# Softmax row-sum reciprocal moved from VectorE to GpSimd, with a new constant tile and its count

A Trainium2 kernel in raw Bass, reviewed for correctness before it was run.

## The reference

~~~python
import numpy as np
import jax
import jax.numpy as jnp
def _softmax(x, axis=-1):
    return jax.nn.softmax(x, axis=axis)
def _gelu(x):
    return jax.nn.gelu(x, approximate=True)
def _silu(x):
    return jax.nn.silu(x)
def _sigmoid(x):
    return jax.nn.sigmoid(x)
def _layernorm(x, axis=-1, eps=1e-05):
    m = jnp.mean(x, axis=axis, keepdims=True)
    v = jnp.var(x, axis=axis, keepdims=True)
    return (x - m) / jnp.sqrt(v + eps)
def _scatter_add(tgt, idx, src, axis=0):
    return tgt.at[idx].add(src)
def _segment_sum(src, seg, n):
    return jax.ops.segment_sum(src, seg, n)
kernel_name = 'mk_flamingo_gated_d1_seqx_r4_055dad'
def setup_inputs(seed: int=0):
    np.random.seed(seed)
    _w = jnp.asarray
    def _rec_inputs():
        import jax
        import jax.numpy as jnp
        _rk = jax.random.key(seed)
        x = -0.0002928 + 1 * jax.random.normal(jax.random.fold_in(_rk, 1), (8, 512, 256), jnp.float32)
        _lenS = 512 - jax.random.randint(jax.random.fold_in(_rk, 7), (8,), 0, max(1, 512 // 4) + 1, jnp.int32)
        _lenS2 = 1024 - jax.random.randint(jax.random.fold_in(_rk, 8), (8,), 0, max(1, 1024 // 4) + 1, jnp.int32)
        _ctx_1024P = jax.random.normal(jax.random.fold_in(_rk, 11), (8, 16, 256), jnp.float32)
        _ctx_1024c = jax.random.dirichlet(jax.random.fold_in(_rk, 511), 0.3 * jnp.ones((16,), jnp.float32), (8, 1024))
        _ctx_1024t = jnp.einsum('bsk,bkd->bsd', _ctx_1024c, _ctx_1024P)
        _ctx_1024t = _ctx_1024t * jax.lax.rsqrt(jnp.mean(jnp.square(_ctx_1024t)) + 1e-12) * 0.953939
        ctx_1024 = -1.52775e-05 + 0.999936 * (_ctx_1024t + 0.3 * jax.random.normal(jax.random.fold_in(_rk, 611), (8, 1024, 256), jnp.float32))
        _g = jax.random.normal(jax.random.fold_in(_rk, 9001), (2, 1), jnp.float32)
        _g = jnp.sign(_g) * jnp.maximum(jnp.abs(_g), 1.0) + (_g == 0) * 1.0
        g_xattn = _g[0]
        g_ffn = _g[1]
        return (x, ctx_1024, g_xattn, g_ffn)
    x, ctx_1024, g_xattn, g_ffn = _rec_inputs()
    def _L0_xattn_setup():
        import jax, jax.numpy as jnp
        import numpy as np
        DIM = 256
        NUM_HEADS = 8
        HEAD_DIM = 64
        INNER = NUM_HEADS * HEAD_DIM
        key = jax.random.key(seed)
        ks = jax.random.split(key, 7)
        B, N, M = (8, 128, 1024)
        x = jax.random.normal(ks[0], (B, N, DIM), dtype=jnp.float32)
        context = jax.random.normal(ks[1], (B, M, DIM), dtype=jnp.float32)
        s_in = 1.0 / np.sqrt(DIM)
        s_inner = 1.0 / np.sqrt(INNER)
        Wq = jax.random.normal(ks[2], (DIM, INNER), dtype=jnp.float32) * s_in
        Wk = jax.random.normal(ks[3], (DIM, INNER), dtype=jnp.float32) * s_in
        Wv = jax.random.normal(ks[4], (DIM, INNER), dtype=jnp.float32) * s_in
        Wo = jax.random.normal(ks[5], (INNER, DIM), dtype=jnp.float32) * s_inner
        bo = jax.random.normal(ks[6], (DIM,), dtype=jnp.float32) * 0.01
        return {'x': x, 'context': context, 'Wq': Wq, 'Wk': Wk, 'Wv': Wv, 'Wo': Wo, 'bo': bo}
    _L0_xattn_all = _L0_xattn_setup()
    _L0_xattn_in = {k: v for k, v in _L0_xattn_all.items() if k in ('Wq', 'Wk', 'Wv', 'Wo', 'bo')}
    del _L0_xattn_all
    def _L0_ffn_setup():
        import jax, jax.numpy as jnp
        import numpy as np
        import math
        DMODEL = 256
        DFF = 1024
        NUM_EXPERTS = 8
        TOPK = 2
        CAP_FACTOR = 1.25
        EPS = 1.1920929e-07
        def _trunc_normal(key, shape, fan_in, scale=1.0):
            std = scale * (1.0 / fan_in) ** 0.5
            return jax.random.truncated_normal(key, -2.0, 2.0, shape, jnp.float32) * std
        key = jax.random.key(seed)
        ks = jax.random.split(key, 5)
        return {'x': jax.random.normal(ks[0], (2, 512, DMODEL), jnp.float32), 'router_weight': _trunc_normal(ks[1], (NUM_EXPERTS, DMODEL), DMODEL), 'ff_pre_act_weight': _trunc_normal(ks[2], (NUM_EXPERTS, DFF, DMODEL), DMODEL), 'gate_weight': _trunc_normal(ks[3], (NUM_EXPERTS, DFF, DMODEL), DMODEL), 'ff_post_act_weight': _trunc_normal(ks[4], (NUM_EXPERTS, DMODEL, DFF), DFF)}
    _L0_ffn_all = _L0_ffn_setup()
    _L0_ffn_in = {k: v for k, v in _L0_ffn_all.items() if k in ('router_weight', 'ff_pre_act_weight', 'gate_weight', 'ff_post_act_weight')}
    del _L0_ffn_all
    return {'x': x, 'ctx_1024': ctx_1024, 'g_xattn': g_xattn, 'g_ffn': g_ffn, 'L0_xattn_Wq': _L0_xattn_in['Wq'], 'L0_xattn_Wk': _L0_xattn_in['Wk'], 'L0_xattn_Wv': _L0_xattn_in['Wv'], 'L0_xattn_Wo': _L0_xattn_in['Wo'], 'L0_xattn_bo': _L0_xattn_in['bo'], 'L0_ffn_router_weight': _L0_ffn_in['router_weight'], 'L0_ffn_ff_pre_act_weight': _L0_ffn_in['ff_pre_act_weight'], 'L0_ffn_gate_weight': _L0_ffn_in['gate_weight'], 'L0_ffn_ff_post_act_weight': _L0_ffn_in['ff_post_act_weight']}
def reference(x, ctx_1024, g_xattn, g_ffn, L0_xattn_Wq, L0_xattn_Wk, L0_xattn_Wv, L0_xattn_Wo, L0_xattn_bo, L0_ffn_router_weight, L0_ffn_ff_pre_act_weight, L0_ffn_gate_weight, L0_ffn_ff_post_act_weight):
    import jax
    import jax.numpy as jnp
    def _L0_xattn_ref(x, context, Wq, Wk, Wv, Wo, bo):
        import jax, jax.numpy as jnp
        import numpy as np
        DIM = 256
        NUM_HEADS = 8
        HEAD_DIM = 64
        INNER = NUM_HEADS * HEAD_DIM
        B, N, _ = x.shape
        M = context.shape[1]
        scale = HEAD_DIM ** (-0.5)
        q = (x @ Wq).reshape(B, N, NUM_HEADS, HEAD_DIM).transpose(0, 2, 1, 3)
        k = (context @ Wk).reshape(B, M, NUM_HEADS, HEAD_DIM).transpose(0, 2, 1, 3)
        v = (context @ Wv).reshape(B, M, NUM_HEADS, HEAD_DIM).transpose(0, 2, 1, 3)
        attn = jax.nn.softmax(jnp.einsum('bhnd,bhmd->bhnm', q, k) * scale, axis=-1)
        out = jnp.einsum('bhnm,bhmd->bhnd', attn, v)
        out = out.transpose(0, 2, 1, 3).reshape(B, N, INNER)
        return out @ Wo + bo
    def _L0_ffn_ref(x, router_weight, ff_pre_act_weight, gate_weight, ff_post_act_weight):
        import jax, jax.numpy as jnp
        import numpy as np
        import math
        DMODEL = 256
        DFF = 1024
        NUM_EXPERTS = 8
        TOPK = 2
        CAP_FACTOR = 1.25
        EPS = 1.1920929e-07
        def _trunc_normal(key, shape, fan_in, scale=1.0):
            std = scale * (1.0 / fan_in) ** 0.5
            return jax.random.truncated_normal(key, -2.0, 2.0, shape, jnp.float32) * std
        orig_shape = x.shape
        h = x.reshape(-1, DMODEL)
        T = h.shape[0]
        logits = jnp.einsum('th,eh->te', h, router_weight)
        probs = jax.nn.softmax(logits.astype(jnp.float32), axis=-1)
        topk_probs, selected = jax.lax.top_k(probs, TOPK)
        topk_probs = topk_probs / jnp.maximum(topk_probs.sum(-1, keepdims=True), EPS)
        flat_tokens = jnp.repeat(jnp.arange(T), TOPK)
        flat_experts = selected.reshape(-1)
        flat_weights = topk_probs.reshape(-1)
        A = T * TOPK
        capacity = max(1, math.ceil(CAP_FACTOR * A / NUM_EXPERTS))
        weight_order = jnp.argsort(-flat_weights, stable=True)
        grouped_order = jnp.argsort(flat_experts[weight_order], stable=True)
        sort_order = weight_order[grouped_order]
        se = flat_experts[sort_order]
        st = flat_tokens[sort_order]
        sw = flat_weights[sort_order]
        counts = jnp.bincount(se, length=NUM_EXPERTS)
        offsets = jnp.cumsum(counts) - counts
        slot = jnp.arange(A) - offsets[se]
        keep = slot < capacity
        sw = jnp.where(keep, sw, 0.0)
        token_wsum = jnp.zeros(T, jnp.float32).at[st].add(sw)
        kept_w = sw / jnp.maximum(token_wsum[st], EPS)
        FC = NUM_EXPERTS * capacity
        dispatch = jnp.where(keep, se * capacity + slot, FC)
        expert_inputs = jnp.zeros((FC + 1, DMODEL), x.dtype).at[dispatch].set(h[st])
        expert_inputs = expert_inputs[:FC].reshape(NUM_EXPERTS, capacity, DMODEL)
        pre = jnp.einsum('ech,edh->ecd', expert_inputs, ff_pre_act_weight)
        gate = jnp.einsum('ech,edh->ecd', expert_inputs, gate_weight)
        expert_out = jnp.einsum('ecd,ehd->ech', pre * jax.nn.silu(gate), ff_post_act_weight)
        eo_flat = jnp.concatenate([expert_out.reshape(FC, DMODEL), jnp.zeros((1, DMODEL), x.dtype)], axis=0)
        updates = eo_flat[dispatch] * kept_w.astype(x.dtype)[:, None]
        out = jnp.zeros((T, DMODEL), x.dtype).at[st].add(updates)
        return out.reshape(orig_shape)
    x = x + jnp.tanh(g_xattn[0]) * _L0_xattn_ref(_layernorm(x, axis=-1), ctx_1024, L0_xattn_Wq, L0_xattn_Wk, L0_xattn_Wv, L0_xattn_Wo, L0_xattn_bo)
    x = x + jnp.tanh(g_ffn[0]) * _L0_ffn_ref(_layernorm(x, axis=-1), L0_ffn_router_weight, L0_ffn_ff_pre_act_weight, L0_ffn_gate_weight, L0_ffn_ff_post_act_weight)
    return x
_drawn_inputs = setup_inputs
def setup_inputs(seed=0):
    import zlib
    import numpy as np
    out = dict(_drawn_inputs(seed))
    spreads = {}
    factors = {'L0_xattn_bo': 3.243}
    for name, (base, spread) in spreads.items():
        noise = np.random.default_rng([zlib.crc32(name.encode()), seed]).standard_normal(out[name].shape)
        drawn = base * np.exp(spread * noise) if base else spread * noise
        out[name] = jnp.asarray(drawn.astype(out[name].dtype))
    for name, factor in factors.items():
        out[name] = (out[name] * factor).astype(out[name].dtype)
    return out
~~~

## The kernel before

This version passed the check below.

Parts that the change does not touch are left out, as marked.

~~~python
from contextlib import ExitStack
import concourse.bass as bass
from concourse import mybir
from concourse.bass import ds
F32 = mybir.dt.float32
F32R = mybir.dt.float32r
BF16 = mybir.dt.bfloat16
I32 = mybir.dt.int32
U32 = mybir.dt.uint32
ALU = mybir.AluOpType
ACT = mybir.ActivationFunctionType
AX = mybir.AxisListType
P = 128
B, N, D = 8, 512, 256
M = 1024
H, DH = 8, 64
INNER = H * DH
T = B * N
KC = D // P
QT = N // P
KT = M // P
UNITS = H * QT
PAIRS = H // 2
SCALE = DH ** -0.5
LN_EPS = 1e-5
E = 8
GROUPS = P // E
GT = T // GROUPS
FF = 1024
FC = FF // P
EPS = 1.1920929e-07
CAPACITY = (T * 2 * 5 + 4 * E - 1) // (4 * E)
WEIGHT_BITS = 30
CHUNK = 256
ST = CHUNK // P
WIDE = 384
WT = WIDE // P
LEAST_BLOCKS = 7
LEAST_CHUNKS = 4
EARLY = 3
LEAST_MORE = 2
MOST_CHUNKS = 2 * T // CHUNK + LEAST_CHUNKS * E
MOST_BLOCKS = ST * MOST_CHUNKS
PAD = LEAST_CHUNKS * CHUNK
PIECE = 512
PIECES = 3 * KC * FF // PIECE
PER_WEIGHT = PIECES // 3
BEHIND = 3
ROWS = T + PAD
ONCE = [[[p] for p in range(h * PIECES // 2, (h + 1) * PIECES // 2)] for h in range(2)]
TWICE = [[2 * n, 2 * n + 1] for n in range(PIECES // 2)]
FILL_A = 24
WIDE_PIECES = [[0, 1], [2, 3], [4, 5], [6, 7], [8, 9], [10], [11]]
LAG = 4
TABLED = 23
RW = D + 4
JOBS = {
# ... lines 58 to 82 left out
START_JOBS = [("x", 0, 0), ("x", 1, 0), ("k", 0, 0), ("q", 0, 0), ("k", 0, 1)]
FIRST_VALUES = {0: [("v", 0, 0), ("v", 0, 1)], 1: [("v", 0, 2)], 2: [("v", 0, 3)]}
FIRST_JOBS = {
    0: [("w", 1, 0), ("k", 1, 0)],
    2: [("w", 1, 1)],
    3: [("k", 1, 1)],
    4: [("w", 1, 2), ("q", 1, 0)],
    6: [("w", 1, 3)],
    7: [("k", 2, 0)],
    8: [("v", 1, 0)],
    9: [("v", 1, 1)],
    10: [("q", 2, 0)],
    12: [("k", 2, 1)],
    13: [("h", 0, 0)],
    14: [("v", 1, 2)],
    16: [("w", 0, 0), ("k", 3, 0)],
    17: [("v", 1, 3), ("w", 0, 1)],
    18: [("h", 1, 0)],
    19: [("l", 0, 0)],
    20: [("w", 0, 2), ("k", 3, 1), ("q", 3, 0)],
    22: [("x", 0, 0)],
    23: [("w", 0, 3), ("x", 1, 0)],
    24: [("v", 0, 0), ("k", 0, 0)],
    26: [("k", 0, 1)],
    27: [("v", 0, 1), ("r", 0, 0)],
    28: [("v", 0, 2), ("q", 0, 0)],
    30: [("v", 0, 3)],
}
FIRST_EARLY = {0: 2, 2: 2, 4: 1, 8: 2, 12: 2, 14: 1, 16: 1, 18: 1, 22: 1, 24: 1, 28: 1, 30: 1}
LN_STEPS = 6
GATE_STEPS = 27
RANK_STEPS = 5
CONSTS = 16
NEXT_FROM = 22
SLOT_OF = {job: u for u, jobs in JOBS.items() for job in jobs}
END_STEPS = 27
LAST_STEPS_OF = {("k", 3, 0): 17, ("k", 3, 1): 18, ("r", 0, 0): 25}
END_JOBS = {0: [("w", 1, 0)], 2: [("w", 1, 1)], 4: [("w", 1, 2)], 6: [("w", 1, 3)],
            12: [("h", 0, 0)], 14: [("h", 1, 0)], 16: [("l", 0, 0)], 22: [("r", 0, 0)]}
LAST_JOBS = {u: [job for job in JOBS.get(u, []) if job not in LAST_STEPS_OF] +
             [job for job, at_step in LAST_STEPS_OF.items() if at_step == u] for u in range(UNITS)}
LAST_HIGHS = {23: 0, 25: 1, 27: 2, 29: 3}
END_HIGHS = {3: 4, 4: 5}
FIRST_LOWS = [0, 2, 4, 6, 1, 3, 5, 7, 8, 9]
SECOND_LOWS = [10, 11]
LOWS_AHEAD = 5
LAST_EARLY = {24: 2, 26: 2, 28: 2, 30: 2, UNITS - 1: 2}
class Body:
    def __init__(self, b, prev, own, nxt, offset, before, table=JOBS):
        self.b, self.prev, self.own, self.nxt, self.before = b, prev, own, nxt, before
        self.offset = offset
        self.steps, place = [], offset
        for u in range(UNITS if own else END_STEPS if prev else len(START_JOBS)):
            mine = []
            if not own and not prev:
                self.steps.append([(START_JOBS[u], place)])
                place += 1
                continue
            if not prev:
                mine += FIRST_VALUES.get(u, [])
            if u % 4 in (1, 2) and (prev if u < 5 else own):
                mine.append(("o", ((u - 5) // 4 * 2 + u % 4 - 1) % (2 * H), 0))
            for job in table.get(u, []):
                if job[0] in "hlr" or job[:2] == ("w", 1):
# ... lines 147 to 158 left out
        self.early = {job: c for step in self.steps[:NEXT_FROM] for job, c in step
                      if not prev and own and job[:2] == ("v", 0)}
    def results(self, u):
        if u > 0:
# ... lines 163 to 174 left out
RING = Body(1, True, True, True, 0, None).end
START = Body(-1, False, False, True, RING, None)
FIRST = Body(0, False, True, True, START.end - RING, START, FIRST_JOBS)
MIDDLE = Body(1, True, True, True, FIRST.end - RING, None)
MIDDLE.before = MIDDLE
LAST = Body(B - 1, True, True, False, MIDDLE.end - RING, MIDDLE, LAST_JOBS)
END = Body(B, True, False, False, LAST.end - RING, LAST, END_JOBS)
# ... lines 182 to 184 left out
def until(eng, sem, value):
    if not isinstance(value, int) or value > 0:
        eng.wait_ge(sem, value)
def build(nc, x, ctx_t, g_attn, g_ffn, wq, wk, wv, wo, bo, rw_t, w1_t, wg_t, w2_t, out):
    lists = nc.dram_tensor("lists", (E * ROWS, RW), F32, kind="Internal").ap()
    pads = nc.dram_tensor("pads", (N, RW), F32, kind="Internal").ap()
    weights_of = nc.dram_tensor("weights_of", (E * T + PAD, 1), F32, kind="Internal").ap()
    with ExitStack() as ctx:
        def sem(name):
            return ctx.enter_context(nc.semaphore(name))
        def tile(where, name, shape, dt=F32):
            return where.enter_context(nc.sbuf_tensor(name, shape, dt))
# ... lines 197 to 217 left out
        q_h = tile(attn, "q_h", [P, 2, N], F32R)
        q_l = tile(attn, "q_l", [P, 2, N], F32R)
        ot_h = tile(attn, "ot_h", [P, 2, N], F32R)
        ot_l = tile(attn, "ot_l", [P, 2, N], F32R)
        ctx_raw = tile(attn, "ctx_raw", [P, KC, M // 2])
        h_flat = ctx_raw[:, :, :].rearrange("p c m -> p (c m)")
        h_t = h_flat.rearrange("p (q c t) -> p q c t", c=KC, t=P)
        x_in = tile(attn, "x_in", [P, QT, D])
        x_sum = tile(attn, "x_sum", [P, QT, D])
        rows = tile(attn, "rows", [P, QT, RW])
        bias_o = tile(attn, "bias_o", [P, D])
        rw = tile(attn, "rw", [P, KC, E])
        ctx_h = tile(attn, "ctx_h", [P, KC, M], F32R)
        ctx_l = tile(attn, "ctx_l", [P, KC, M], F32R)
        xt_h = tile(attn, "xt_h", [P, KC, N], F32R)
        xt_l = tile(attn, "xt_l", [P, KC, N], F32R)
        v_hl = tile(attn, "v_hl", [P, 2, KT, 2, 4, DH], F32R)
        probs = tile(attn, "probs", [P, 4, M])
        pt_h = tile(attn, "pt_h", [P, 2, KT, 2 * P], F32R)
        pt_l = tile(attn, "pt_l", [P, 2, KT, 2 * P], F32R)
        tile(attn, "spare", [P, 4, N])
        neg_max = tile(attn, "neg_max", [P, 4])
        row_sum = tile(attn, "row_sum", [P, 4])
        row_rec = tile(attn, "row_rec", [P, 4])
        earlier = tile(attn, "earlier", [P, P], BF16)
        ones = tile(attn, "ones", [P, P], BF16)
        chosen = tile(attn, "chosen", [P, QT, E], BF16)
        stats = tile(attn, "stats", [P, 2, QT, 6])
        mean_var = tile(attn, "mean_var", [P, 2, QT, 2])
        norm = tile(attn, "norm", [P, 2, 6, QT])
        minus_half = tile(attn, "minus_half", [P, QT])
        rev = tile(attn, "rev", [P, E])
        token = tile(attn, "token", [P, QT])
        gate = tile(attn, "gate", [P, 8, QT, E])
        gate1 = tile(attn, "gate1", [P, 8, QT])
        quotient = tile(attn, "quotient", [P, 3, 2, QT])
        oh = tile(attn, "oh", [P, 2, QT, E])
        oh_x = tile(attn, "oh_x", [P, 2, QT, E])
        row_f = tile(attn, "row_f", [P, 2, QT])
        list_row = tile(attn, "list_row", [P, 2, QT], U32)
        attn.close()
        first = ExitStack()
        w_first = [tile(first, f"{n}_first", [P, KC * FF]) for n in ("w1", "wg", "w2")]
        first.close()
        moe = ExitStack()
        def weight(name, dt=F32R):
            return tile(moe, name, [P, KC * FF], dt)
        w1_l0, wg_l0, w2_l0 = (weight(n) for n in ("w1_l0", "wg_l0", "w2_l0"))
        w1_h1, wg_h1 = (weight(n) for n in ("w1_h1", "wg_h1"))
        w1_raw, wg_raw = (weight(n, F32) for n in ("w1_raw", "wg_raw"))
        et_h = tile(moe, "et_h", [P, KC, WIDE], F32R)
        et_l = tile(moe, "et_l", [P, KC, WIDE], F32R)
        silu = tile(moe, "silu", [P, WIDE])
        tile(moe, "rest_of_q_l", [P, P])
        w2_raw = weight("w2_raw", F32)
        tile(moe, "kept_h_t", [P, KC, M // 2])
        e_rows = tile(moe, "e_rows", [P, WT, RW])
        early_weight = tile(moe, "early_weight", [P, EARLY, ST])
        early_token = tile(moe, "early_token", [P, EARLY, ST], U32)
        y_weight = tile(moe, "y_weight", [P, WT])
        next_token = tile(moe, "next_token", [P, WT])
        y_token = tile(moe, "y_token", [P, WT], U32)
        y_at = tile(moe, "y_at", [P, WT], U32)
# ... lines 281 to 307 left out
        scores = banks.enter_context(nc.psum_tensor("scores", [P, 2, M], F32))
        turned = banks.enter_context(nc.psum_tensor("turned", [P, KT, P], F32))
        ring = banks.enter_context(nc.psum_tensor("ring", [P, 2, 512], F32))
        banks.close()
        banks = ExitStack()
        ffn1 = banks.enter_context(nc.psum_tensor("ffn1", [P, 3, 512], F32))
        e_turned = banks.enter_context(nc.psum_tensor("e_turned", [P, KC, 512], F32))
        ffn2 = banks.enter_context(nc.psum_tensor("ffn2", [P, WT, 512], F32))
# ... lines 316 to 332 left out
        neg_done = sem("neg_done")
        exp_done = sem("exp_done")
        rec_done = sem("rec_done")
        scaled = sem("scaled")
        turned_done = sem("turned_done")
# ... lines 338 to 422 left out
        def batches(eng, run):
            run(FIRST)
            for b in range(1, B - 1):
                run(MIDDLE.of(b))
            run(LAST)
        def closing(step, rows_of, up_part, down_part, early_end, search):
            def both(g, c):
# ... lines 430 to 476 left out
        def _(sp):
# ... lines 478 to 495 left out
            def start():
# ... lines 497 to 505 left out
                sp.dma_start(rw[:, :, :], rw_t.rearrange("(c p) e -> p c e", p=P))\
                    .then_inc(small_loaded, 16)
                sp.wait_ge(consts, CONSTS)
                sp.dma_start(pads.rearrange("(q p) c -> p q c", p=P), rows[:, :, :])\
                    .then_inc(first_pads, 16)
# ... lines 511 to 570 left out
            load_rows(0, ST)
            sp.wait_ge(scores_done, UNITS * B)
            for i in range(2):
                sp.wait_ge(w_loaded[i], 16)
# ... lines 575 to 607 left out
                with sp.Fori(1, chunks) as j:
                    free = sp.snap(j + EARLY + 1)
                    row = sp.snap(j * CHUNK + EARLY * CHUNK)
                    sp.wait_ge(e_turned_done, free)
                    sp.wait_ge(token_seen, free)
                    alone(sp)
                    load_rows(row, WT)
                for i in range(3):
                    sp.wait_ge(w_split, PIECES + PER_WEIGHT * (i + 1))
                    alone(sp)
                    load_w(sp, i, 2)
            rest_of_first()
            for e in range(1, E):
                expert(e)
            total = sp.value_load(table[0:1, 3, 0:1], min_val=1, max_val=MOST_CHUNKS)
            free = sp.snap(total + EARLY + 1)
            blocks = sp.value_load(table[0:1, 3, 2:3], min_val=1, max_val=MOST_BLOCKS)
            all_added = sp.snap(blocks * 16 + 16 * ST)
            sp.wait_ge(e_turned_done, free)
            sp.wait_ge(token_seen, free)
            alone(sp)
            load_rows(0, WT)
            sp.wait_ge(rows_loaded, 16)
            sp.wait_ge(added, all_added)
            alone(sp)
            sp.wait_ge(early_added, 16 * ST * EARLY)
        @block.gpsimd
        def _(pool):
            def const(ins):
                ins.then_inc(consts, 1)
            const(nc.gpsimd.memset(minus_half[:, :], -0.5))
            const(nc.gpsimd.memset(ident[:, :], 1.0))
            const(nc.gpsimd.memset(same_expert[:, :], 1.0))
            const(nc.gpsimd.memset(earlier[:, :], 1.0))
            const(nc.gpsimd.memset(ones[:, :], 1.0))
            const(nc.gpsimd.memset(same_group[:, :], 0.0))
            const(nc.gpsimd.memset(rows[:, :, :], 0.0))
            const(nc.gpsimd.iota(rev[:, :], [[-1, E]], base=E, channel_multiplier=0,
                                 allow_small_or_imprecise_dtypes=True))
            const(nc.gpsimd.iota(token[:, :], [[P, QT]], base=0, channel_multiplier=1,
                                 allow_small_or_imprecise_dtypes=True))
            const(nc.gpsimd.iota(expert_row[:, :], [[ROWS, E]], base=0, channel_multiplier=0,
                                 allow_small_or_imprecise_dtypes=True))
            const(nc.gpsimd.iota(list_end[:, :], [[ROWS, E]], base=0, channel_multiplier=0,
                                 allow_small_or_imprecise_dtypes=True))
            pool.wait_ge(consts, 7)
            const(nc.gpsimd.iota(rows[:, :, D:D + 1], [[P, QT], [0, 1]], base=T + CHUNK,
                                 channel_multiplier=1, allow_small_or_imprecise_dtypes=True))
            const(nc.gpsimd.affine_select(out=ident[:, :], in_=ident[:, :], compare_op=ALU.is_equal,
                                          fill=0.0, base=0, pattern=[[-1, P]], channel_multiplier=1))
            const(nc.gpsimd.affine_select(out=earlier[:, :], in_=earlier[:, :],
                                          compare_op=ALU.is_gt, fill=0.0, base=0, pattern=[[1, P]],
                                          channel_multiplier=-1))
            grid = same_expert[:, :].rearrange("p (e c) -> p e c", e=E)
            const(nc.gpsimd.affine_select(out=grid, in_=grid, compare_op=ALU.is_ge, fill=0.0, base=0,
                                          pattern=[[-GROUPS, E], [0, GROUPS]], channel_multiplier=1))
            pool.wait_ge(consts, 15)
            const(nc.gpsimd.affine_select(out=grid, in_=grid, compare_op=ALU.is_ge, fill=0.0,
                                          base=GROUPS - 1, pattern=[[GROUPS, E], [0, GROUPS]],
                                          channel_multiplier=-1))
            def more_consts():
                nc.gpsimd.affine_select(out=before_it[:, :], in_=same_expert[:, :],
                                        compare_op=ALU.is_gt, fill=0.0, base=0, pattern=[[1, P]],
# ... lines 671 to 699 left out
            def scatter(b, i):
                q, k = i // 2, i % 2
                if i == 0:
                    pool.wait_ge(list_row_done, at(b, 1, 1))
                    alone(pool)
                    pool.wait_ge(lists_padded, at(b, 16, 16))
                    alone(pool)
                nc.gpsimd.indirect_dma_start(
                    lists[:, :], bass.IndirectOffsetOnAxis(ap=list_row[:, k, q:q + 1], axis=0),
                    rows[:, q, :], None).then_inc(listed, 16)
            def join_low(body, u):
                i = ((u - 6) // 4 * 2 + 1) % (2 * H)
                part, m = i // 4 % 2, i // 2 % 2
                toks = slice(m * 2 * P, (m + 1) * 2 * P)
                wait_drained(pool, body, body.where[("o", i, 0)])
                nc.gpsimd.tensor_tensor(ot_l[:, part, toks], o_rest[:, part, toks], o_low[:, part, toks],
                                        ALU.add).then_inc(ot_done, 1)
            def low_first(p):
                i, cols = p // PER_WEIGHT, slice(p % PER_WEIGHT * PIECE, (p % PER_WEIGHT + 1) * PIECE)
                pool.wait_ge(w_first_hi, p // 2 + 1)
                nc.gpsimd.tensor_tensor(w_l[0][i][:, cols], w_first[i][:, cols],
                                        w_h[0][i][:, cols].bitcast(F32), ALU.subtract)\
                    .then_inc(w_split, 1)
            def run(body):
                for u in range(len(body.steps)):
                    step(body, u)
            def step(body, u):
                b = body.b
                if True:
                    if body.own if u > 0 else body.prev:
                        k = (u - 1) % 4
                        pool.wait_ge(rec_done, at(b, UNITS, u))
                        alone(pool)
                        nc.gpsimd.tensor_scalar(probs[:, k, :], probs[:, k, :],
                                                row_rec[:, k:k + 1], 1.0,
                                                ALU.mult, ALU.mult).then_inc(scaled, 1)
                    if u % 4 == 3 and body is not END and (body.prev if u < 4 else body.own):
                        join_low(body, u - 1)
                    if body is FIRST and u == 3:
                        more_consts()
                    if body is END and u == 0:
                        pool.wait_ge(listed, 16 * 2 * QT * (B - 1))
                        for p in FIRST_LOWS[:LOWS_AHEAD]:
                            low_first(p)
                        join_low(body, 2)
                        for p in FIRST_LOWS[LOWS_AHEAD:]:
                            low_first(p)
                    if body is END and u == 9:
                        wait_filled(pool, body, body.where[("w", 1, 3)])
                        nc.gpsimd.memset(zeros[:, :, :], 0.0).then_inc(zeros_ready, 1)
                    if body.prev:
                        if u == 8:
                            power(1, b - 1)
                        if u == 11 and body.own:
                            pool.wait_ge(first_pads, 16)
                            normalise(1, b - 1, x_sum, rows)
                        if body is MIDDLE or body.own and body is not LAST:
                            if u in (29, 30):
                                for k in range(QT):
                                    scatter(b - 1, QT * (u - 29) + k)
                        if body is LAST and u in range(27, 31):
                            for k in range(2):
                                scatter(b - 1, 2 * (u - 27) + k)
                        if u == UNITS - 1 and body is not LAST:
                            pool.wait_ge(listed, at(b - 1, 16 * 2 * QT, 16 * 2 * QT))
                            alone(pool)
# ... lines 766 to 854 left out
            def expert(e, early):
# ... lines 856 to 859 left out
                blocks = pool.value_load(table[0:1, 5, ds(e, 1)], min_val=0,
                                         max_val=MOST_BLOCKS)
                if early is not None:
                    gather_early(early)
                    pool.wait_ge(added, blocks * 16 + 16 * ST)
# ... lines 865 to 887 left out
        def _(pe):
# ... lines 889 to 891 left out
            def make_scores(body, u):
                b, pair, q = body.b, u // (2 * QT), u // 2 % QT
                buf, toks = pair % 2, slice(q * P, (q + 1) * P)
                if q == 0:
                    wait_all_drained(pe, body, [body.place(("q", pair, 0))] +
                                     [body.place(("k", pair, keys)) for keys in range(2)])
                until(pe, exp_done, at(b, UNITS, u))
                for n, (st, mv) in enumerate(((q_h, k_h), (q_h, k_l), (q_l, k_h))):
                    for half in range(2):
# ... lines 901 to 907 left out
            def turn(body, n):
                pe.wait_ge(scaled, at(body.b, UNITS, n + 1))
                for j in range(2):
                    until(pe, pt_lo, at(body.b, 2 * UNITS, 2 * n - 1 + j))
                    for kt in range(4 * j, 4 * j + 4):
                        last = nc.tensor.transpose(turned[:, kt, :],
                                                   probs[:, n % 4, kt * P:(kt + 1) * P], ident[:, :])
                    last.then_inc(turned_done, 1)
            def wait_for_job(body, u, what):
# ... lines 917 to 919 left out
                if kind == "o":
                    m = i - 2 * H if u < 5 else i
                    pe.wait_ge(pt_lo, at(b, 2 * UNITS, 2 * (m // 2 * 4 + 3 + m % 2)))
                    if i % H == 0:
                        reads = [body.place(("v", i // H, keys)) for keys in range(4)]
# ... lines 925 to 1016 left out
            def step(body, u):
# ... lines 1018 to 1023 left out
                for what, c in body.steps[u]:
                    run_job(body, u, what, c)
            pe.wait_ge(consts, CONSTS)
            for [(what, c)] in START.steps:
                run_job(START, NEXT_FROM, what, c)
# ... lines 1029 to 1137 left out
            def rows_of(g):
                if g == 0:
                    pe.wait_ge(pt_lo, 2 * UNITS * B)
                    pe.wait_ge(exp_done, UNITS * B)
                turn_rows(g * 16 + 16, ST)
            def early(g, c):
# ... lines 1144 to 1187 left out
        def _(act):
# ... lines 1189 to 1225 left out
            def high_turned(b, n):
                toks = slice((n // 2 % 2) * P, (n // 2 % 2 + 1) * P)
                for j in range(2):
                    act.wait_ge(turned_done, at(b, 2 * UNITS, 2 * n + j + 1))
                    keys = slice(4 * j, 4 * j + 4)
                    hi(pt_h[:, n % 2, keys, toks], turned[:, keys, :]).then_inc(pt_hi, 1)
            def exponent(b, n):
                k = n % 4
                act.wait_ge(neg_done, at(b, UNITS, n + 1))
                nc.scalar.activation(probs[:, k, :], scores[:, n % 2, :], ACT.Exp,
                                     bias=neg_max[:, k:k + 1], accum_out=row_sum[:, k:k + 1])\
                    .then_inc(exp_done, 1)
            def run(body):
                for u in range(len(body.steps)):
                    step(body, u)
            def step(body, u):
                b = body.b
                if True:
                    jobs = body.results(u)
                    first = len(jobs) if u % 2 == 0 else 1
                    for what, c in jobs[:first]:
                        drain(body, u - 1, what, c)
                    if body is LAST and u == UNITS - 1:
                        high_turned(b, u - 2)
                    if body.own and u % 2 == 1:
                        exponent(b, u)
                    for what, c in jobs[first:]:
                        drain(body, u - 1, what, c)
                    if (body.prev if u < 2 else body.own) and not (body is LAST and u == UNITS - 1):
                        high_turned(b, u - 2)
                    if body.own and u % 2 == 0:
                        exponent(b, u)
                    if body.prev and u == body.route_from():
                        wait_drained(act, body, body.where[("l", 0, 0)])
                        nc.scalar.activation(gate[:, 1, :, :], gate[:, 0, :, :], ACT.Exp)\
                            .then_inc(gate_exp, 1)
                    n = LAST_HIGHS.get(u) if body is LAST else END_HIGHS.get(u) if body is END else None
                    if n is not None:
                        i, half = n // 2, n % 2
                        cols = slice(half * 2 * PIECE, (half + 1) * 2 * PIECE)
# ... lines 1266 to 1372 left out
        def _(v):
# ... lines 1374 to 1417 left out
            def route(b, part):
# ... lines 1419 to 1432 left out
                if part == 3:
                    step(nc.vector.reciprocal(gate1[:, 4, :], gate1[:, 3, :]))
                if part == 4:
                    step(nc.vector.tensor_tensor(prob, expd, wide(gate1[:, 4, :]), ALU.mult))
# ... lines 1437 to 1461 left out
                if part == 19:
                    step(nc.vector.reciprocal(gate1[:, 3, :], gate1[:, 7, :]))
                both, inverse = gate1[:, 0:2, :], twice(gate1[:, 3, :])
                first, rest, small = (quotient[:, k, :, :] for k in range(3))
# ... lines 1466 to 1511 left out
            def drain(body, u, what, c):
# ... lines 1513 to 1528 left out
                if kind == "w":
# ... lines 1530 to 1532 left out
                    if i == 1:
                        v.wait_ge(neg_done, at(body.b, UNITS, 0))
                    wait_filled(v, body, c)
                    part = x_sum[:, j, :]
# ... lines 1537 to 1560 left out
            def highest(b, n):
                k = n % 4
                v.wait_ge(scores_done, at(b, UNITS, n + 1))
                nc.vector.tensor_reduce(
                    neg_max[:, k:k + 1], scores[:, n % 2, :].rearrange("p (a c) -> p a c", a=2),
                    AX.XY, ALU.max, negate=True).then_inc(neg_done, 1)
            def low_turned(b, n, j):
                keys, toks = slice(4 * j, 4 * j + 4), slice((n // 2 % 2) * P, (n // 2 % 2 + 1) * P)
                v.wait_ge(pt_hi, at(b, 2 * UNITS, 2 * n + j + 1))
                lo(pt_l[:, n % 2, keys, toks], turned[:, keys, :],
                   pt_h[:, n % 2, keys, toks]).then_inc(pt_lo, 1)
            def low_first(p):
                i, cols = p // PER_WEIGHT, slice(p % PER_WEIGHT * PIECE, (p % PER_WEIGHT + 1) * PIECE)
                v.wait_ge(w_first_hi, p // 2 + 1)
                lo(w_l[0][i][:, cols], w_first[i][:, cols], w_h[0][i][:, cols]).then_inc(w_split, 1)
            def between(body, u, gap):
                b = body.b
                if body.prev:
                    n = {(6, 4): 0, (7, 4): 1, (8, 0): 2, (8, 3): 3, (9, 4): 4, (10, 0): 5, (10, 2): 6, (10, 4): 7}.get((u, gap))
                    if n is not None:
                        if n in (0, 1):
                            wait_drained(v, body, body.where[("w", 1, 2 * n + 1)])
                        layer(1, b - 1, x_sum, n)
                    if body is END and u == 11 and gap == 0:
                        v.wait_ge(ln_ready[1], at(b - 1, 1, 1))
                        for q in range(QT):
                            nc.vector.tensor_scalar(rows[:, q, 0:D], x_sum[:, q, :],
                                                    norm[:, 1, 4, q:q + 1], norm[:, 1, 5, q:q + 1],
                                                    ALU.mult, ALU.add).then_inc(normed[1], 1)
                    later = 2 if body is END and u > 23 else 0
                    n = 2 + (u - body.route_from() - later) * 4 + gap - 1
                    if u >= body.route_from() and gap > 0 and n <= GATE_STEPS and \
                            not (body is END and u in (22, 23)):
                        route(b - 1, n)
                if body.nxt:
                    n = {(12, 4): 0, (13, 0): 1, (13, 4): 2, (14, 0): 3, (15, 0): 4, (15, 4): 5,
                         (16, 0): 6, (16, 4): 7}.get((u, gap))
                    if n is not None:
                        if n == 0:
                            v.wait_ge(x_loaded, at(b + 1, 16, 16))
                        layer(0, b + 1, x_in, n)
            def reciprocal(b, n):
                k = n % 4
                v.wait_ge(exp_done, at(b, UNITS, n + 1))
                nc.vector.reciprocal(row_rec[:, k:k + 1], row_sum[:, k:k + 1]).then_inc(rec_done, 1)
            def run(body):
                for u in range(len(body.steps)):
                    step(body, u)
            def step(body, u):
                b = body.b
                if True:
                    if body is LAST and u == 28:
                        wait_drained(v, body, body.where[("r", 0, 0)])
                        nc.vector.tensor_scalar(list_end[:, 0:1], list_end[:, 0:1],
                                                float(EARLY * CHUNK), None, ALU.max)\
                            .then_inc(gap_done, 1)
                    if body is FIRST and u == 7:
                        v.wait_ge(tanh_done, 1)
                        nc.vector.tensor_scalar(bias_o[:, :], bias_o[:, :], tanh_g[:, 0:1], None,
                                                ALU.mult).then_inc(bias_done, 1)
                    if body is FIRST and u == 7:
                        split_raw(3, x_sum[:, :, :], wo_l[:, :, :], wo_h[:, :, :])
                    jobs = body.results(u)
                    done = 0
                    if body.own and u >= 2:
                        done = {FIRST: FIRST_EARLY, LAST: LAST_EARLY}.get(body, {}).get(u, 0)
                    late = [(what, c) for what, c in jobs if body is LAST and done and what[0] == "r"]
                    jobs = [job for job in jobs if job not in late]
                    first = len(jobs) if u % 2 == 0 else 1
                    for what, c in jobs[:first]:
                        drain(body, u - 1, what, c)
                    between(body, u, 0)
                    if body.own and u % 2 == 0:
                        highest(b, u)
                        for j in range(done):
                            low_turned(b, u - 2, j)
                        if body is LAST and u == UNITS - 2:
                            reciprocal(b, u)
                        highest(b, u + 1)
                    for what, c in late:
                        drain(body, u - 1, what, c)
                    between(body, u, 1)
                    if body is LAST and u == UNITS - 1:
                        for j in range(2):
                            low_turned(b, u - 2, j)
                    if body.own and u % 2 == 1:
                        reciprocal(b, u)
                    for what, c in jobs[first:]:
                        drain(body, u - 1, what, c)
                    between(body, u, 2)
                    if (body.prev if u < 2 else body.own) and done < 1:
                        low_turned(b, u - 2, 0)
                    if body.own and u % 2 == 0 and not (body is LAST and u == UNITS - 2):
                        reciprocal(b, u)
                    between(body, u, 3)
                    if (body.prev if u < 2 else body.own) and done < 2:
                        low_turned(b, u - 2, 1)
                    between(body, u, 4)
                    if body is END and u == 8:
                        v.wait_ge(w_split, len(FIRST_LOWS))
                        alone(v)
                        for p in SECOND_LOWS:
                            low_first(p)
            def start():
                x0, x1, k0, q0, k1 = (step[0] for step in START.steps)
                v.wait_ge(x_loaded, 16)
                for part in range(4):
                    layer(0, 0, x_in, part)
                v.wait_ge(ctx_hi, 1)
                lo(ctx_l[:, :, 0:M // 2], ctx_raw[:, :, :], ctx_h[:, :, 0:M // 2])\
                    .then_inc(ctx_split, 1)
                for part in range(4, 8):
                    layer(0, 0, x_in, part)
                v.wait_ge(ln_ready[0], 1)
                for q in range(QT):
                    nc.vector.tensor_scalar(x_in[:, q, :], x_in[:, q, :], norm[:, 0, 4, q:q + 1],
                                            norm[:, 0, 5, q:q + 1], ALU.mult, ALU.add)\
                        .then_inc(normed[0], 1)
                split_first(0)
                split_first(1)
                drain(START, NEXT_FROM, *x0)
                drain(START, NEXT_FROM, *x1)
                drain(START, NEXT_FROM, *k0)
                split_first(2)
                drain(START, NEXT_FROM, *q0)
                drain(START, NEXT_FROM, *k1)
            v.wait_ge(consts, CONSTS)
            start()
            batches(v, run)
# ... lines 1690 to 1693 left out
            def search(slot):
# ... lines 1695 to 1807 left out
                if part == 6:
                    v.wait_ge(wsum_done, 1)
                    own(nc.vector.tensor_scalar(rank, misc[:, GT:2 * GT], EPS, None, ALU.max))
                    v.wait_ge(search_seq, TABLED + 11)
                    own(nc.vector.reciprocal(room, rank))
                    v.wait_ge(search_seq, TABLED + 12)
                    v.wait_ge(kept, 1)
# ... lines 1815 to 1867 left out
            def up_step(g, c, pieces, e, parity, blocks, n):
# ... lines 1869 to 1877 left out
                lo(act_l[:, c, cols], act_f[:, c % 2, cols], act_h[:, c, cols]).then_inc(act_lo, 1)
                if c == FC - 1 and n is not None:
                    v.wait_ge(et_more_hi, n + 1)
                    lo(et_l[:, :, CHUNK:WIDE], e_turned[:, :, CHUNK:WIDE], et_h[:, :, CHUNK:WIDE])\
# ... lines 1882 to 1927 left out
def kernel(x, ctx_1024, g_xattn, g_ffn, L0_xattn_Wq, L0_xattn_Wk, L0_xattn_Wv, L0_xattn_Wo,
# ... lines 1929 to 1949 left out
    args = {name: nc.dram_tensor(name, a.shape, mybir.dt.from_np(a.dtype), kind="ExternalInput").ap()
            for name, a in arrays.items()}
    out = nc.dram_tensor("out", (ROWS, D), F32, kind="ExternalOutput").ap()
# ... lines 1953 to 1956 left out
~~~

## The change

The change takes the per-unit softmax reciprocal off VectorE, which also carries the row maxima, the low-part splits, layer norm and routing. GpSimd, which already scales the probabilities, now computes `row_rec` itself as `row_sum` to the power minus one, using a new `minus_one` constant tile. It waits for the exponential directly through `exp_done` and then for its own `rec_done` before scaling. `CONSTS` grows by one for the extra memset.

~~~diff
--- before.py
+++ after.py
@@ -111,9 +111,9 @@
 FIRST_EARLY = {0: 2, 2: 2, 4: 1, 8: 2, 12: 2, 14: 1, 16: 1, 18: 1, 22: 1, 24: 1, 28: 1, 30: 1}
 LN_STEPS = 6
 GATE_STEPS = 27
 RANK_STEPS = 5
-CONSTS = 16
+CONSTS = 17
 NEXT_FROM = 22
 SLOT_OF = {job: u for u, jobs in JOBS.items() for job in jobs}
 END_STEPS = 27
 LAST_STEPS_OF = {("k", 3, 0): 17, ("k", 3, 1): 18, ("r", 0, 0): 25}
@@ -245,8 +245,9 @@
         stats = tile(attn, "stats", [P, 2, QT, 6])
         mean_var = tile(attn, "mean_var", [P, 2, QT, 2])
         norm = tile(attn, "norm", [P, 2, 6, QT])
         minus_half = tile(attn, "minus_half", [P, QT])
+        minus_one = tile(attn, "minus_one", [P, 1])
         rev = tile(attn, "rev", [P, E])
         token = tile(attn, "token", [P, QT])
         gate = tile(attn, "gate", [P, 8, QT, E])
         gate1 = tile(attn, "gate1", [P, 8, QT])
@@ -635,8 +636,9 @@
         def _(pool):
             def const(ins):
                 ins.then_inc(consts, 1)
             const(nc.gpsimd.memset(minus_half[:, :], -0.5))
+            const(nc.gpsimd.memset(minus_one[:, :], -1.0))
             const(nc.gpsimd.memset(ident[:, :], 1.0))
             const(nc.gpsimd.memset(same_expert[:, :], 1.0))
             const(nc.gpsimd.memset(earlier[:, :], 1.0))
             const(nc.gpsimd.memset(ones[:, :], 1.0))
@@ -727,8 +729,11 @@
                 b = body.b
                 if True:
                     if body.own if u > 0 else body.prev:
                         k = (u - 1) % 4
+                        pool.wait_ge(exp_done, at(b, UNITS, u))
+                        nc.gpsimd.tensor_tensor(row_rec[:, k:k + 1], row_sum[:, k:k + 1], minus_one[:, :],
+                                                ALU.pow).then_inc(rec_done, 1)
                         pool.wait_ge(rec_done, at(b, UNITS, u))
                         alone(pool)
                         nc.gpsimd.tensor_scalar(probs[:, k, :], probs[:, k, :],
                                                 row_rec[:, k:k + 1], 1.0,
@@ -1598,12 +1603,8 @@
                     if n is not None:
                         if n == 0:
                             v.wait_ge(x_loaded, at(b + 1, 16, 16))
                         layer(0, b + 1, x_in, n)
-            def reciprocal(b, n):
-                k = n % 4
-                v.wait_ge(exp_done, at(b, UNITS, n + 1))
-                nc.vector.reciprocal(row_rec[:, k:k + 1], row_sum[:, k:k + 1]).then_inc(rec_done, 1)
             def run(body):
                 for u in range(len(body.steps)):
                     step(body, u)
             def step(body, u):
@@ -1633,26 +1634,20 @@
                     if body.own and u % 2 == 0:
                         highest(b, u)
                         for j in range(done):
                             low_turned(b, u - 2, j)
-                        if body is LAST and u == UNITS - 2:
-                            reciprocal(b, u)
                         highest(b, u + 1)
                     for what, c in late:
                         drain(body, u - 1, what, c)
                     between(body, u, 1)
                     if body is LAST and u == UNITS - 1:
                         for j in range(2):
                             low_turned(b, u - 2, j)
-                    if body.own and u % 2 == 1:
-                        reciprocal(b, u)
                     for what, c in jobs[first:]:
                         drain(body, u - 1, what, c)
                     between(body, u, 2)
                     if (body.prev if u < 2 else body.own) and done < 1:
                         low_turned(b, u - 2, 0)
-                    if body.own and u % 2 == 0 and not (body is LAST and u == UNITS - 2):
-                        reciprocal(b, u)
                     between(body, u, 3)
                     if (body.prev if u < 2 else body.own) and done < 2:
                         low_turned(b, u - 2, 1)
                     between(body, u, 4)
~~~

## The check

The check is the build for the chip, then a run in the instruction-level simulator with its race detector on. The run must end, and the outputs must be finite and agree with the reference within bounds. The ways it can end:

A. it passes
B. a data race: two accesses to the same memory (SBUF, PSUM or DRAM) that nothing orders, a PSUM bank conflict among them
C. a semaphore race: a wait that different increments can meet, or an increment or clear that is not ordered with a wait and can change what the wait sees
D. deadlock or hang: instructions wait on each other for ever, whether the build finds the cycle, the simulator stops, or the run times out
E. NaN or inf turns up in an output or on the way
F. wrong values: finite, but they differ from the reference by more than the check allows
G. a read of memory that was never written or still holds another tile's data, or an access out of bounds
H. the build refuses the kernel: no space, an operand or instruction that the hardware rules do not allow, or a check of the builder such as low-precision accumulation
I. the chip stops the program with an error

## The review, before the run

**Counts on `consts` (highest risk).** The new `memset(minus_one)` is the second increment, so every later constant moves up by one. `CONSTS` went from 16 to 17, but two waits inside the GpSimd block use literals that the diff leaves alone.

Before the change:
- 1 to 7 were `minus_half`, `ident`, `same_expert`, `earlier`, `ones`, `same_group`, `rows`.
- 8 to 11 were the iotas `rev`, `token`, `expert_row`, `list_end`.
- 12 was the iota into `rows`; 13 was `ident`, 14 `earlier`, 15 the first `grid` select, 16 the second.
- `pool.wait_ge(consts, 7)` therefore closed exactly on the `rows` memset, and `pool.wait_ge(consts, 15)` exactly on the first `grid` select.

After the change:
- The seventh increment is `same_group`, and the `rows` memset is the eighth. The iota into `rows[:, :, D:D + 1]` overwrites part of that memset's output after a wait that does not cover it. This is a write after write.
- The fifteenth increment is the `earlier` select, and the first `grid` select is the sixteenth. The second select has `out=grid, in_=grid` and directly follows the first, with a wait that is already met without it. This is a read and a write of `same_expert` with no completion edge from its producer.

Both pairs run on GpSimd. The Trainium skill's GPSIMD Engine Reference says that consecutive Pool instructions are not a barrier and that completion holds back only what waits on the semaphore. Each core here touches its own partitions, so values may come out right, but a detector that orders by semaphores has no edge. The kernel treats same-engine order as insufficient elsewhere: `v.wait_ge(search_seq, TABLED + 12)` on VectorE, and the new `pool.wait_ge(rec_done, ...)` on GpSimd's own increment. The values 8 and 16 would restore the edges.

**Constants read elsewhere.** The visible waits on PE, VectorE and SP use `CONSTS`, so they cover all seventeen. `minus_one` is the second increment and is covered by the wait for 7.

**`rec_done`.** There is one GpSimd increment per unit. Steps 1 to 31 serve units 0 to 30, and step 0 of the next body serves unit 31 with `k = 3`. The value `at(b, UNITS, u)` matches, and END runs only `u == 0`. VectorE no longer increments it, so a single producer remains.

**`row_sum`.** ACT writes it through `accum_out`, and GpSimd reads it after `exp_done`. Reuse comes four units later. The pow of unit n precedes `scaled` n, then PE's `turn`, `turned_done`, and ACT's `high_turned`, which ACT runs before `exponent` n+4. Safe.

**`row_rec`.** Only GpSimd touches it now. The scale waits on `rec_done`. The pow of n+4 waits on `exp_done`, which follows `scaled` n through the same chain. Safe.

**`neg_max`.** VectorE has lost its own wait on `exp_done`. `highest(n)` still waits on `scores_done`, and PE waited on `exp_done` before making those scores, so ACT's read of unit n-4 is finished. Safe.

**Lost transitive order.** GpSimd used to learn of VectorE's progress through `rec_done`. `join_low` has `wait_drained`, and `scatter` has `list_row_done` and `lists_padded`. `power` and `normalise` are not shown in full, so a small doubt remains.

**Deadlock.** Exponent u-1 needs at most `scaled` of unit u-3, so moving the producer to GpSimd makes no cycle.

**Space and overlay.** The tile holds four bytes per partition near the end of the `attn` stack. It shifts only small tiles, `rev` onward. The matched offsets (`rest_of_q_l`, `kept_h_t`) come earlier and do not move.

**Operands and numerics.** All three `[P, 1]` operands are fp32 in SBUF. With the maximum subtracted, `row_sum` is about 1 or more, so `x ** -1` is finite and close to the reciprocal.

**Least trust:** the literal waits 7 and 15 in the GpSimd constant setup.

Chances: A 10%, B 81%, C 2%, D 1%, E 1%, F 1%, G 1%, H 3%, I 0%.

Forecast: B

## The result

The version failed with a data race.

~~~text
RaceCondition: Single-core race (core 0)
WRITE(rows) without proper synchronization with prior op WRITE(rows) which is Pool instruction #12, but this WRITE is only synchronized with Pool instructions through #11.
Prior Instruction I-887 :  PL Memset out=[dt.float32@rows_set:[[1040, 128], [1, 1040]]] mode=Const constant=0  update:S[consts]++1
Current Instruction I-893 :  PL Iota wait:S[consts]>=7 out=[dt.float32@rows_set+256:[[1040, 128], [260, 4]]] pattern=[[128, 4], [0, 1]] base=4352 channel_multiplier=1  update:S[consts]++1
~~~

## The repair

A later version passed the same check. Against the failing version:

~~~diff
--- before.py
+++ after.py
@@ -631,19 +631,18 @@
             sp.wait_ge(rows_loaded, 16)
             sp.wait_ge(added, all_added)
             alone(sp)
             sp.wait_ge(early_added, 16 * ST * EARLY)
         @block.gpsimd
         def _(pool):
             def const(ins):
                 ins.then_inc(consts, 1)
             const(nc.gpsimd.memset(minus_half[:, :], -0.5))
-            const(nc.gpsimd.memset(minus_one[:, :], -1.0))
             const(nc.gpsimd.memset(ident[:, :], 1.0))
             const(nc.gpsimd.memset(same_expert[:, :], 1.0))
             const(nc.gpsimd.memset(earlier[:, :], 1.0))
             const(nc.gpsimd.memset(ones[:, :], 1.0))
             const(nc.gpsimd.memset(same_group[:, :], 0.0))
             const(nc.gpsimd.memset(rows[:, :, :], 0.0))
             const(nc.gpsimd.iota(rev[:, :], [[-1, E]], base=E, channel_multiplier=0,
                                  allow_small_or_imprecise_dtypes=True))
             const(nc.gpsimd.iota(token[:, :], [[P, QT]], base=0, channel_multiplier=1,
@@ -661,18 +660,19 @@
                                           compare_op=ALU.is_gt, fill=0.0, base=0, pattern=[[1, P]],
                                           channel_multiplier=-1))
             grid = same_expert[:, :].rearrange("p (e c) -> p e c", e=E)
             const(nc.gpsimd.affine_select(out=grid, in_=grid, compare_op=ALU.is_ge, fill=0.0, base=0,
                                           pattern=[[-GROUPS, E], [0, GROUPS]], channel_multiplier=1))
             pool.wait_ge(consts, 15)
             const(nc.gpsimd.affine_select(out=grid, in_=grid, compare_op=ALU.is_ge, fill=0.0,
                                           base=GROUPS - 1, pattern=[[GROUPS, E], [0, GROUPS]],
                                           channel_multiplier=-1))
+            const(nc.gpsimd.memset(minus_one[:, :], -1.0))
             def more_consts():
                 nc.gpsimd.affine_select(out=before_it[:, :], in_=same_expert[:, :],
                                         compare_op=ALU.is_gt, fill=0.0, base=0, pattern=[[1, P]],
                                         channel_multiplier=-1).then_inc(more_done, 1)
                 group = same_group[:, :].rearrange("p (e c) -> p e c", e=E)
                 for k in range(E):
                     pool.wait_ge(more_done, 1 + k)
                     nc.gpsimd.affine_select(out=group, in_=group, compare_op=ALU.not_equal, fill=1.0,
                                             base=-GROUPS * k, pattern=[[0, E], [-1, GROUPS]],
@@ -724,18 +724,20 @@
                     .then_inc(w_split, 1)
             def run(body):
                 for u in range(len(body.steps)):
                     step(body, u)
             def step(body, u):
                 b = body.b
                 if True:
                     if body.own if u > 0 else body.prev:
                         k = (u - 1) % 4
+                        if body is FIRST and u == 1:
+                            pool.wait_ge(consts, CONSTS)
                         pool.wait_ge(exp_done, at(b, UNITS, u))
                         nc.gpsimd.tensor_tensor(row_rec[:, k:k + 1], row_sum[:, k:k + 1], minus_one[:, :],
                                                 ALU.pow).then_inc(rec_done, 1)
                         pool.wait_ge(rec_done, at(b, UNITS, u))
                         alone(pool)
                         nc.gpsimd.tensor_scalar(probs[:, k, :], probs[:, k, :],
                                                 row_rec[:, k:k + 1], 1.0,
                                                 ALU.mult, ALU.mult).then_inc(scaled, 1)
                     if u % 4 == 3 and body is not END and (body.prev if u < 4 else body.own):
~~~

## Which parts matter

Each of these was run through the same check:

- only the part of the repair at lines 640 to 640 (from `const(nc.gpsimd.memset(minus_one[:, :], -1.0))`) of the failing version: deadlocked ("DeadlockException: Deadlock detected! / simulate(): machine quiescent with 20 timeline(s) still parked — deadlock: /   core 0 I-16999: parked on SemWait { wait: SyncWait { sync_type: semaphore, id: 126, ant_name: Some("filled"), wait_mode: sem_ge_imm, wait_value: Some(1), wait_reg: None }, receive_overhead_ns: 8 }")
- only the part of the repair at lines 670 to 670 (from `def more_consts():`) of the failing version: failed with a data race, as before
- only the part of the repair at lines 733 to 733 (from `pool.wait_ge(exp_done, at(b, UNITS, u))`) of the failing version: failed with a data race, as before
- the repair without its part at lines 640 to 640 (from `const(nc.gpsimd.memset(minus_one[:, :], -1.0))`) of the failing version: failed with a data race, as before
- the repair without its part at lines 670 to 670 (from `def more_consts():`) of the failing version: deadlocked ("DeadlockException: Deadlock detected! / simulate(): machine quiescent with 19 timeline(s) still parked — deadlock: /   core 0 I-17000: parked on SemWait { wait: SyncWait { sync_type: semaphore, id: 126, ant_name: Some("filled"), wait_mode: sem_ge_imm, wait_value: Some(1), wait_reg: None }, receive_overhead_ns: 8 }")
- the repair without its part at lines 733 to 733 (from `pool.wait_ge(exp_done, at(b, UNITS, u))`) of the failing version: passed the check

## Why

**The fault.** Each GpSimd instruction passed to `const(...)` raises `consts` by one. Two waits in that block name a position in the sequence by a literal: `pool.wait_ge(consts, 7)` and `pool.wait_ge(consts, 15)`. The failing version inserts `const(nc.gpsimd.memset(minus_one[:, :], -1.0))` as the second constant, so every later constant moves up by one. `CONSTS` was raised to 17, but the literals were left.

**The arithmetic.** Before the change the seventh increment was `memset(rows[:, :, :], 0.0)`. The wait for 7 therefore covered exactly the write that the next iota, into `rows[:, :, D:D + 1]`, overlaps. After the change the seventh is the `same_group` memset and the `rows` memset is the eighth.

The message says this. The iota waits on `S[consts]>=7` and is "only synchronized with Pool instructions through #11", while the memset is #12. If the constants are numbered consecutively, #11 is `same_group` and #12 is `rows`. The two writes overlap: the memset fills 1040 elements per partition, and the iota writes element 256 of each of the four 260-element rows, with base 4352 = `T + CHUNK`.

The wait for 15 is off in the same way. It now ends at the `earlier` select, while the first `grid` select is sixteenth and the second reads its output. The tool stopped at the first pair, so no run shows that the second would be reported alone.

**What removes it.** The cure has two parts that must go together: deleting the memset at line 640, and adding it as the last constant, just before `def more_consts():`. The sequence before both waits is then what it was in the passing version, so 7 and 15 again end on the right producers. `minus_one` becomes increment 17, matching `CONSTS`. This restores the order; it does not hide the pair from the checker.

The part runs agree:
- Deleting alone deadlocks. Sixteen increments remain, and `pe.wait_ge(consts, CONSTS)` and `v.wait_ge(consts, CONSTS)` stand ahead of the START work on their engines and need 17. The tool prints a wait on `filled` for value 1. That this increment comes from PE work behind the `consts` wait is an inference, as those lines are left out.
- Adding alone leaves the early memset in place, so the race stays. The same holds for the repair without the deletion.
- The repair without the addition deadlocks for want of the seventeenth increment.
- The repair without the wait added in `step` passes, and that wait alone still races.

**What has nothing to do with it.** The added `pool.wait_ge(consts, CONSTS)` is redundant here. The order from the `minus_one` memset to the `ALU.pow` is already carried by visible lines. VectorE waits for `CONSTS` before `start()`, `highest` raises `neg_done`, `exponent` waits on that and raises `exp_done`, and GpSimd waits on `exp_done` before the pow. Moving the reciprocal itself needed no correction, since the repaired version keeps it and passes.

Keeping the memset second and changing the literals to 8 and 16 should restore the same edges (not run).

## On a chip

Harm on a chip looks unlikely but is not settled. The Trainium skill's GPSIMD Engine Reference gives each core its own 16 partitions and has it start the next instruction once its share of the last is done, and its stale-read warning concerns partitions that a different core wrote, whereas both writes here should fall to the same core on each partition. If the memset did land late, column `D` of the padding rows would hold 0 instead of its number from `T + CHUNK` upward.

## The review in hindsight

The review named both the cause and the letter. The deciding step was listing the constants by number before and after the insertion, ending in "The seventh increment is `same_group`, and the `rows` memset is the eighth." The tool's #11 and #12 are that pair, and the iota it reports is the one the review named.

It also declined to rely on GpSimd program order. It pointed to the kernel's own habit of waiting on an engine's own increment, such as `pool.wait_ge(rec_done, ...)`. That is what turned "values may come out right" into a forecast of B instead of a pass.

Its second suspect, the wait for 15, follows from the same count, but no run isolates it. Its proposed values 8 and 16 are consistent with the evidence but were not run; the repair moved the memset instead. Its closed suspicions on `row_rec`, `row_sum`, `neg_max` and overlay space fit the repaired version, which leaves all of those lines alone and passes.

## What to carry to other kernels

When an instruction that increments a shared semaphore is inserted into a sequence, recount every wait on that semaphore, including literal values in the middle of the sequence and not only the named total. Where one engine raises the semaphore in order, a new increment ahead of the producer that a literal wait counts to makes that wait end one producer early; appended after the last producer that a literal counts to, it leaves those literals right and changes the total. The number of increments and the total must change together: here one increment fewer than `CONSTS` deadlocked. Here the race detector did not accept program order on GpSimd between two instructions whose outputs overlap: they needed a semaphore edge.
